# A change to a kernel

A Trainium2 kernel in raw Bass for eight cores. Each change is traced through the code before it is run; then its result is given, and at the end why.

## The inputs

From the reference program:

~~~python
kernel_name = 'mk_seq_preln_d1_jaxref_r8_7c46b5'
~~~

The reference program's inputs, by name, type and shape, before any split over the cores:

~~~text
L0_attn_x: float32 [1, 2048, 128]
L0_attn_Wq: float32 [128, 128]
L0_attn_Wkv: float32 [256, 128]
L0_attn_Wo: float32 [128, 128]
L0_ffn_w_gate: float32 [352, 128]
L0_ffn_w_up: float32 [352, 128]
L0_ffn_w_down: float32 [128, 352]
~~~

## The kernel

This version passes the check below. Parts that the changes do not touch are left out, as marked.

~~~python
from contextlib import ExitStack
import concourse.bass as bass
from concourse import mybir
F32 = mybir.dt.float32
BF16 = mybir.dt.bfloat16
I32 = mybir.dt.int32
U32 = mybir.dt.uint32
ALU = mybir.AluOpType
ACT = mybir.ActivationFunctionType
AX_X = mybir.AxisListType.X
P = 128
CORES = 8
N, D = 2048, 128
HEADS, DH = 16, 8
PAIRS = HEADS // 2
INNER = 352
BLOCK = 16
LN_EPS = 1e-5
DEN_EPS = 1e-8
MASKED = -3.0e38
CHUNK = 512
TILES = CHUNK // P
CHUNKS = N // CHUNK
KEY_TILES = N // P
OWN = N // CORES
SEGS = OWN // P
SUB = P // CORES
SUBS = OWN // SUB
GROUP = 2 * SUB
STRIP = GROUP * CORES
GROUPS = P // GROUP
QUAD = 4
QUADS = HEADS // QUAD
PARTS_MAX = 4
Q_PARTS = (0, 0, 1, 1, 0, 2)
K_PARTS = (0, 1, 0, 1, 2, 0)
PRODUCTS = len(Q_PARTS)
MAX_ROW = 2 * DH * PRODUCTS
ONES_BY_VEC = 3
BANKS = 7
ACC_BANK = BANKS
P_RING = 12
HALF = INNER // 2
EXPONENT = 0x7F800000
ROUND_BASE = 1.5 * 2.0 ** 22
TIE_DOWN = 1.0 - 2.0 ** -22
W_ROWS = 88
W_TILES = 2 * INNER // W_ROWS
W_JOBS = W_TILES // 2
Q_STEPS = 9
WARM_UP = 40
WARM_STEP = 3
DOWN_ROWS = HALF // 2
DOWN_TILES = INNER // DOWN_ROWS
UNITS = [(s, g) for s in range(SEGS) for g in range(QUADS)]
SETUPS = ("q", *range(CHUNKS))
SPLIT_ON_VEC = ("q", 0, 1)
POOL_STEPS = (6, 7, 8)
ACT_LOADS = (1,)
POOL_SPREADS = (("q", 1), (0, 2), (0, 5), (1, 1), (2, 1), (2, 2))
def block_no(b):
    return SETUPS.index(b)
def block_tiles(b):
    return SEGS if b == "q" else TILES
def quant_engine(job, i):
    return "pool" if i in POOL_STEPS and not (job[0] in "xh" and job[1] == SEGS - 1) else "vec"
def spread_queue(b, r):
    return "pool" if (b, r) in POOL_SPREADS else "sync"
def score_banks(s):
    banks = []
    for r in range(GROUPS):
        keys = STRIP * (GROUPS * s + r + 1)
        for n in range(keys // CHUNK):
            banks.append([(r, n * CHUNK, CHUNK, (n + 1) * CHUNK == keys, n)])
    banks.append([(r, STRIP * (GROUPS * s + r), STRIP, True, PARTS_MAX - 1) for r in range(0, GROUPS, 2)])
    return sorted(banks, key=bank_chunk)
def bank_chunk(bank):
    return max((k0 + w - 1) // CHUNK for _, k0, w, _, _ in bank)
def prob_subs(s, kt):
    return range(max(s * SUBS // SEGS, kt), (s + 1) * SUBS // SEGS)
def prob_width(s, kt):
    return SUB * len(prob_subs(s, kt))
def key_tiles(s):
    return (s + 1) * KEY_TILES // SEGS
def on_diagonal(s, kt):
    return kt >= s * KEY_TILES // SEGS
ENGINES = ("pe", "act", "vec", "pool", "sp", "dma")
START = {"pe": 6.6, "act": 1.0, "vec": 4.3, "pool": 2.7, "sp": 0.7, "dma": 0.9}
LATENCY = 0.2
SAME_ENGINE = 0.1
LOAD_LATENCY = 2.2
DMA_LATENCY = 1.3
DMA_US = 0.6
POOL_DMA_US = 0.8
ISSUE_US = 0.42
SPREAD_US = 0.55
LOAD_US = {"q": 0.6, "w": 1.2, "wf": 2.4}
CHUNK_LOAD_US = 1.25
QUANT_US = (0.33, 0.08, 0.12, 0.25, 0.16, 0.16, 0.25, 0.25, 0.25)
JOBS = [("w", r) for r in range(W_JOBS)] + [("wd", r) for r in range(2)]
JOBS += [(name, m, half) for name in "xh" for m in range(SEGS) for half in range(2)]
STAGES = {
    "load_w": (("act", ISSUE_US), ("dma", LOAD_US["w"])), "load_wf": (("sp", 2 * ISSUE_US), ("dma", LOAD_US["wf"])),
    "warm": (("pe", 0.165),), "qp_zero": (("pool", 1.85),), "ones": (("act", 5.6),),
    "counts": (("pool", 0.25),), "ln_rstd": (("pool", 1.2),),
    "proj_v": (("pe", 0.87), ("act", 0.5)), "part_1": (("act", 0.52),), "part_2": (("act", 0.52),),
    "max": (("vec", 0.1), ("pool", 0.9)), "max_T": (("pe", 0.25), ("act", 0.55)),
    "acc": (("act", 0.2),), "out_T": (("pe", 0.11), ("vec", 0.5)), "attn_T": (("pe", 0.11), ("act", 0.2)),
    "out_proj": (("pe", 0.22), ("vec", 0.2)), "f_stats": (("vec", 0.4),), "f_rstd": (("pool", 1.2),),
    "f_norm": (("vec", 0.26),), "f_T": (("pe", 0.11), ("act", 0.2)), "gate_up": (("pe", 0.6), ("act", 0.25), ("vec", 0.55)),
    "h_T": (("pe", 0.22), ("act", 0.28)), "down_0": (("pe", 0.43),), "down": (("pe", 0.43), ("vec", 0.2), ("sp", DMA_US)),
    "w_T": (("pe", 0.45), ("act", 0.4)), "wd_T": (("pe", 0.43), ("act", 0.5)),
}
SHARED_USERS = {"x_T", "proj", "proj_v", "max_T", "out_T", "attn_T", "out_proj", "f_T", "gate_up", "h_T", "down_0", "down",
                "w_T", "wd_T"}
NO_BANK = {"pv", "warm", "down"}
IN_ORDER = {"load", "counts", "ln_stats", "ln_rstd", "ln_norm", "proj", "rest_1", "part_2", "part_3", "max"}
BANK_SHARE = {"score": 2, "prob": 5}
def spreads(b, queue=None):
    which = Q_PARTS if b == "q" else K_PARTS
    return [(r, part) for r, part in enumerate(which) if queue in (None, spread_queue(b, r))]
def whole_in_bank(b):
    return b in SPLIT_ON_VEC[1:]
def stages(step):
    kind, *a = step
    if kind == "score":
        u, j = a
        bank = score_banks(UNITS[u][0])[j]
        return ("pe", 0.215 + 0.107 * sum(diag for *_, diag, _ in bank)), ("vec", 0.65)
    if kind in ("prob", "pv"):
        u, kt = a
        n = prob_width(UNITS[u][0], kt)
        if kind == "pv":
            return ("pe", 0.01 + n * 0.00167),
        return ("pe", 0.01 + 4 * n / 2400 + 0.04 * on_diagonal(UNITS[u][0], kt)), ("act", 0.08 + 4 * n / 1200)
    if kind == "quant":
        job, i = a
        by = quant_engine(job, i)
        width = {"x": 0.25, "h": 0.72, "w": 1.0, "wd": 0.72}[job[0]]
        return (by, (0.06 + QUANT_US[i] * width) * (1 if by == "vec" else 2.6)),
    if kind == "load":
        return ("act" if a[0] in ACT_LOADS else "sp", ISSUE_US), ("dma", LOAD_US.get(a[0], CHUNK_LOAD_US))
    if kind == "spread":
        return (("sp", DMA_US) if spread_queue(*a) == "sync" else ("pool", POOL_DMA_US)), ("dma", SPREAD_US)
    if kind in ("ln_stats", "ln_norm"):
        return ("vec", 0.12 + 0.28 * block_tiles(a[0]) if kind == "ln_stats" else 0.26 * block_tiles(a[0])),
    if kind == "x_T":
        return ("pe", 0.11 * block_tiles(a[0])), ("act", 0.05 + 0.11 * block_tiles(a[0]))
    if kind == "proj":
        if a[0] == "q":
            return ("pe", 0.43), ("vec", 0.6)
        return ("pe", 0.86), ("act", 0.48 if whole_in_bank(a[0]) else 0.96)
    if kind in ("rest_1", "part_3"):
        return ("vec" if a[0] in SPLIT_ON_VEC else "pool", 0.6 if a[0] in SPLIT_ON_VEC else 1.25),
    return STAGES[kind]
def drained_by(step):
    if step[0] == "proj" and whole_in_bank(step[1]):
        return ("rest_1", step[1]), "vec"
    if step[0] in ("score", "out_T", "out_proj", "gate_up", "down") or step == ("proj", "q"):
        return step, "vec"
    return step, "act"
def needs(step, eng):
    kind, *a = step
    def after(*before, extra=0.0, by=None):
        return [(before, by or stages(before)[-1][0], extra)]
    if kind == "load" and a[0] in ACT_LOADS and eng == "act":
        return after("load_w", by="act")
    if kind == "ones":
        return [need for c in ACT_LOADS for need in after("load", c, by="act")]
    if kind == "load_wf" and eng == "sp":
        return after("load", CHUNKS - 1, by="sp")
    if kind == "ln_stats":
        return after("load", a[0], extra=LOAD_LATENCY) + (after("ln_norm", SETUPS[block_no(a[0]) - 2])
                                                         if block_no(a[0]) >= 2 else [])
    if kind == "proj_v" and eng == "act":
        return after("part_2", a[0])
    if kind == "proj" and a[0] == "q" and eng == "pe":
        return after("x_T", "q") + after("load_w", extra=LOAD_LATENCY)
    if kind == "counts" and a[0] == 0:
        return after("load_w", extra=LOAD_LATENCY)
    if kind == "spread" and eng != "dma":
        b, r = a
        part = (Q_PARTS if b == "q" else K_PARTS)[r]
        first = ("part_1" if b == "q" else "proj", b)
        part_there = [(first, "act", 0.0)] if part == 0 else after(("part_2", "part_3")[part - 1], b)
        return part_there + (after("qp_zero") if b == "q" else [])
    if kind == "score" and eng == "pe":
        blocks = ["q", bank_chunk(score_banks(UNITS[a[0]][0])[a[1]])]
        return after("ones") + [need for b in blocks for r, _ in spreads(b) for need in after("spread", b, r, extra=DMA_LATENCY)]
    if kind == "max" and eng == "vec":
        return [need for j in range(len(score_banks(UNITS[a[0]][0]))) for need in after("score", a[0], j)]
    if kind == "prob":
        u, kt = a
        if eng == "pe":
            return after("max_T", u)
        i = PROBS.index((u, kt))
        return after("pv", *PROBS[i - P_RING]) if i >= P_RING else []
    if kind == "pv":
        u, kt = a
        c = kt // TILES
        return (after("prob", u, kt) + after("proj_v", c) + after("counts", c) +
                (after("acc", u - 1) if kt == 0 and u > 0 else []))
    if kind == "acc":
        return after("pv", a[0], key_tiles(UNITS[a[0]][0]) - 1) + ([(("out_T", a[0] - 1), "pe", 0.0)] if a[0] > 0 else [])
    if kind == "attn_T" and eng == "pe":
        return [need for g in range(QUADS) for need in after("out_T", UNITS.index((a[0], g)))]
    if kind == "quant":
        job, i = a
        if i > 0:
            return after("quant", job, i - 1, extra=SAME_ENGINE)
        if job[0] in "xh":
            return after("f_norm", job[1]) if job[0] == "x" else after("gate_up", *job[1:])
        return after("load_wf", extra=LOAD_LATENCY)
    if eng == "pe" and kind in ("f_T", "h_T", "w_T", "wd_T"):
        jobs = {"f_T": [("x", *a, half) for half in range(2)], "h_T": [("h", *a)],
                "w_T": [("w", r) for r in range(W_JOBS)], "wd_T": [("wd", r) for r in range(2)]}[kind]
        return [need for job in jobs for need in after("quant", job, Q_STEPS - 1)]
    if kind == "gate_up" and eng == "pe":
        return after("f_T", a[0]) + after("w_T", 0) + after("w_T", 1)
    if kind == "down_0":
        return after("h_T", a[0], 0) + after("wd_T")
    if kind == "down" and eng == "pe":
        return after("h_T", a[0], 1) + after("down_0", a[0])
    if kind == "warm":
        return {"start": [], "x": after("out_proj", SEGS - 1), "h": after("gate_up", SEGS - 1, 0)}[a[0]]
    chain = {"ln_rstd": "ln_stats", "ln_norm": "ln_rstd", "x_T": "ln_norm", "proj": "x_T", "proj_v": "x_T", "part_1": "proj",
             "part_2": "rest_1", "part_3": "part_2", "out_T": "acc", "out_proj": "attn_T", "f_stats": "out_proj",
             "f_rstd": "f_stats", "f_norm": "f_rstd", "max_T": "max"}
    if kind == "rest_1":
        return [(("part_1" if a[0] == "q" else "proj", a[0]), "act", 0.0)]
    if kind in chain and eng == stages(step)[0][0]:
        return after(chain[kind], *a)
    return []
WARM_STEPS = [(where, i) for where, count in (("start", 44), ("x", 26), ("h", 26)) for i in range(count)]
PROBS = [(u, kt) for u, (s, _) in enumerate(UNITS) for kt in range(key_tiles(s))]
def all_steps():
    steps = [(kind, b) for kind in ("load", "ln_stats", "ln_rstd", "ln_norm", "x_T", "proj", "rest_1", "part_2", "part_3")
             for b in SETUPS]
    steps += [(kind, c) for kind in ("counts", "proj_v") for c in range(CHUNKS)]
    steps += [("warm", *w) for w in WARM_STEPS]
    steps += [("qp_zero",), ("ones",), ("load_w",), ("load_wf",), ("part_1", "q"), ("w_T", 0), ("w_T", 1), ("wd_T",)]
    steps += [("spread", b, r) for part in range(3) for b in SETUPS for r, p in spreads(b) if p == part]
    steps += [("score", u, j) for u, (s, _) in enumerate(UNITS) for j in range(len(score_banks(s)))]
    steps += [(kind, *p) for kind in ("prob", "pv") for p in PROBS]
    steps += [(kind, u) for kind in ("max", "max_T", "acc", "out_T") for u in range(len(UNITS))]
    steps += [("quant", job, i) for job in JOBS for i in range(Q_STEPS)]
    steps += [(kind, m) for kind in ("attn_T", "out_proj", "f_stats", "f_rstd", "f_norm", "f_T", "down_0", "down")
              for m in range(SEGS)]
    return steps + [(kind, m, half) for kind in ("gate_up", "h_T") for m in range(SEGS) for half in range(2)]
URGENT = -100.0
URGENT_PATIENCE = 0.6
PATIENCE = {"pe": 0.13, "act": 0.58, "vec": 0.03, "pool": 0.19, "sp": 0.07, "dma": 0.0}
RANK = {"score": -5.81, "max": -20.66, "ffn": 6.82, "weights": 41.99, "setup": (-15.0, -14.0, -13.0, -12.0, -11.0), "proj_v": 5.9,
        "pv_lag": -0.43}
def rank(step):
    kind, *a = step
    if kind == "score":
        u, j = a
        return u + RANK["score"] + j / 100
    if kind in ("max", "max_T"):
        return a[0] + RANK["max"]
    if kind in ("prob", "pv"):
        return a[0] + a[1] / key_tiles(UNITS[a[0]][0]) - (RANK["pv_lag"] if kind == "pv" else 0)
    if kind in ("acc", "out_T"):
        return a[0] - 2.0
    if kind == "quant":
        job, i = a
        if job[0] in ("w", "wd"):
            return RANK["weights"] + 0.01 * JOBS.index(job)
        return RANK["ffn"] if job[1] < SEGS - 1 else URGENT + 0.1 * job[2]
    if kind in ("w_T", "wd_T", "load_wf"):
        return RANK["weights"]
    if step == ("f_norm", SEGS - 1):
        return URGENT - 1
    if kind in ("attn_T", "out_proj", "f_stats", "f_rstd", "f_norm", "f_T", "gate_up", "h_T", "down_0", "down"):
        return RANK["ffn"] if a[0] < SEGS - 1 else URGENT
    if kind == "warm":
        return 1000.0
    if kind in ("load_w", "qp_zero", "ones"):
        return RANK["setup"][0] - 1.0
    if kind in ("proj_v", "counts"):
        return RANK["setup"][block_no(a[0])] + RANK["proj_v"]
    return RANK["setup"][block_no(a[0])]
def make_orders():
    steps = all_steps()
    tasks = [(step, eng) for step in steps for eng, _ in stages(step)]
    time_of = {(step, eng): us for step in steps for eng, us in stages(step)}
    before, followers = {}, {task: [] for task in tasks}
    for step in steps:
        engines = [eng for eng, _ in stages(step)]
        for i, eng in enumerate(engines):
            need = [((s, e), extra + LATENCY * (e != eng)) for s, e, extra in needs(step, eng)]
            if i > 0:
                need.append(((step, engines[i - 1]), LATENCY))
            before[step, eng] = need
    fixed = [[("prob", *p) for p in PROBS], [("pv", *p) for p in PROBS]]
    for kind in IN_ORDER:
        fixed.append([s for s in steps if s[0] == kind])
    for chain in fixed:
        for s, t in zip(chain, chain[1:]):
            for eng, _ in stages(t):
                if (s, eng) in time_of:
                    before[t, eng].append(((s, eng), 0.0))
    for task, need in before.items():
        for t, _ in need:
            followers[t].append(task)
    left = {task: len(need) for task, need in before.items()}
    open_tasks = {eng: [] for eng in ENGINES}
    ends, clock = {}, dict(START)
    orders = {eng: [] for eng in ENGINES}
    free_at, holder = [0.0] * BANKS, [None] * BANKS
    frees, bank_of, held_before, in_use = {}, {}, {}, dict.fromkeys(BANK_SHARE, 0)
    to_reduce = []
    def release(task):
        ready = max([ends[t] + extra for t, extra in before[task]], default=0.0)
        open_tasks[task[1]].append((ready, task[0]))
    for task in tasks:
        if not left[task]:
            release(task)
    while any(open_tasks.values()):
        best = None
        for eng in ENGINES:
            choices = []
            for ready, step in open_tasks[eng]:
                kind = step[0]
                if eng == "pe" and kind not in NO_BANK:
                    free = [t for t in free_at if t is not None]
                    if not free or in_use.get(kind, -1) >= BANK_SHARE.get(kind, 0):
                        continue
                    ready = max(ready, min(free))
                elif eng == "vec" and kind == "score" and step != to_reduce[0]:
                    continue
                choices.append((max(ready, clock[eng]), rank(step), ready, step))
            if choices:
                soon = min(choices)[0] + PATIENCE[eng]
                choices = [c for c in choices if c[0] <= soon + URGENT_PATIENCE * (c[1] < URGENT)]
                start, _, _, step = min(choices, key=lambda c: (c[1], c[2]))
                if best is None or start < best[0]:
                    best = start, eng, step
        start, eng, step = best
        open_tasks[eng] = [o for o in open_tasks[eng] if o[1] != step]
        task = step, eng
        orders[eng].append(step)
        ends[task] = clock[eng] = start + time_of[task]
        if eng == "pe" and step[0] not in NO_BANK:
            bank = min((t, b) for b, t in enumerate(free_at) if t is not None)[1]
            user = ("down", step[1]) if step[0] == "down_0" else step
            bank_of[step] = bank_of[user] = bank
            if holder[bank]:
                held_before[step] = holder[bank]
            holder[bank], free_at[bank] = user, None
            frees[drained_by(user)] = user
            if step[0] in BANK_SHARE:
                in_use[step[0]] += 1
            if step[0] == "score":
                to_reduce.append(step)
        if task in frees:
            user = frees[task]
            free_at[bank_of[user]] = ends[task] + LATENCY
            if user[0] in BANK_SHARE:
                in_use[user[0]] -= 1
            if user[0] == "score":
                to_reduce.pop(0)
        for t in followers[task]:
            left[t] -= 1
            if not left[t]:
                release(t)
    return orders, bank_of, held_before
def bass_preln_attention_fp4_ffn(nc, x_keys, x_own, w_attn, w_gate_up, w_down, out):
    orders, bank_of, held_before = make_orders()
    def numbers(eng, *kinds):
        return {s: i for i, s in enumerate(s for s in orders[eng] if s[0] in kinds)}
# ... lines 373 to 385 left out
    with ExitStack() as ctx:
        def sb(name, shape, dt):
            return ctx.enter_context(nc.sbuf_tensor(name, shape, dt))
        def sem(name):
            return ctx.enter_context(nc.semaphore(name))
        QP = sb("QP", [P, PAIRS, 2, OWN], BF16)
        KP = sb("KP", [P, PAIRS, N], BF16)
# ... lines 393 to 440 left out
        ps = ctx.enter_context(nc.psum_tensor("ps", [P, 8, CHUNK], F32))
# ... lines 442 to 454 left out
        shared_filled = sem("shared_filled")
# ... lines 456 to 464 left out
        pv_done, acc_drained = sem("pv_done"), sem("acc_drained")
# ... lines 466 to 471 left out
        def filled(step):
            return shared_no[step] + 1
        def wait_drained(eng, step):
            if step[0] == "score":
                eng.wait_ge(score_reduced, score_no[step] + 1)
            elif step[0] == "prob":
                eng.wait_ge(prob_done, prob_no[step] + 1)
            else:
                by, n = drain_no[step]
                eng.wait_ge(shared_drained[by], n)
        def wait_quant(eng, job, i=Q_STEPS - 1):
            by, n = step_done[job, i]
            eng.wait_ge(quant_done[by], n)
        def wait_spread(eng, b):
            eng.wait_ge(qk_spread[b], 16 * len(spreads(b, "sync")))
            if spreads(b, "pool"):
                eng.wait_ge(qk_spread_2[b], 16 * len(spreads(b, "pool")))
        def tiles_until(b):
            return sum(block_tiles(k) for k in SETUPS[:block_no(b) + 1])
        def blocks(ap):
            return ap.rearrange("p (b k) -> p b k", k=BLOCK)
# ... lines 493 to 505 left out
        def split_by(b):
            return "vec" if b in SPLIT_ON_VEC else "pool"
        def split_count(b):
            return sum(split_by(k) == split_by(b) for k in SETUPS[:block_no(b) + 1])
# ... lines 510 to 525 left out
        def wait_rest(eng, b):
            if whole_in_bank(b):
                wait_drained(eng, ("proj", b))
            else:
                same = [k for k in SETUPS if split_by(k) == split_by(b) and not whole_in_bank(k)]
                eng.wait_ge(rest_done[split_by(b)], same.index(b) + 1)
        def wait_part(eng, b, part):
            if b == "q":
                eng.wait_ge(qp_cleared, 1)
            if part < 2:
                eng.wait_ge((part1_done, part2_done)[part], block_no(b) + 1)
            else:
                eng.wait_ge(part3_done[split_by(b)], split_count(b))
        def spread_to(b):
            if b == "q":
                return QP[:].rearrange("p a h i -> p a (h i)"), Q_PARTS
            return KP[:, :, b * CHUNK:(b + 1) * CHUNK], K_PARTS
        def quantise(eng, unit, job, i):
            data, a, m, (amax, scale, inv), rows, nb = quant_views(job)
            def per_block(ap):
                return ap.unsqueeze(2).broadcast_to([rows, nb, BLOCK])
# ... lines 547 to 555 left out
            if i == 0:
                ins = unit.tensor_reduce(amax, blocks(data), AX_X, ALU.max, apply_absolute_value=True)
            elif i == 1:
                ins = unit.tensor_scalar(scale, amax, 1.0 / 6.0, 1e-12, ALU.mult, ALU.max)
# ... lines 560 to 602 left out
            def link(ins):
                chain[0] += 1
                ins.then_inc(pool_chain, 1)
                return chain[0]
# ... lines 607 to 674 left out
        def _(act):
            for step in orders["act"]:
# ... lines 677 to 708 left out
                elif kind == "proj":
# ... lines 710 to 713 left out
                    nc.scalar.copy(parts[:, slot, 0], ps[:, bank]).then_inc(part1_done, 1)
                    if not whole_in_bank(b):
                        nc.scalar.copy(qk_rest[:, slot], ps[:, bank]).then_inc(shared_drained["act"], 1)
                elif kind == "gate_up":
# ... lines 718 to 745 left out
                            ps[MAX_ROW:MAX_ROW + 3, bank].rearrange("p (r h i) -> p r h i", r=GROUPS, i=GROUP))
                    elif kind == "attn_T":
                        last = nc.scalar.copy(attn_T[:, a[0]], src[:, 0:P])
                    elif kind == "f_T":
                        last = nc.scalar.copy(fxq_T[:, a[0]], src[:, 0:P])
                    elif kind == "w_T":
                        last = nc.scalar.copy(wgu_T[:, a[0] * INNER:(a[0] + 1) * INNER], src[:, 0:INNER])
                    else:
                        dst = hq_T[:, a[0], 2 * a[1]:2 * a[1] + 2] if kind == "h_T" else wd_T[:]
                        tiles = 2 if kind == "h_T" else DOWN_TILES
                        last = nc.scalar.copy(dst, ps[0:DOWN_ROWS, bank, 0:tiles * P].rearrange("p (j i) -> p j i", i=P))
                    last.then_inc(shared_drained["act"], 1)
        @block.vector
        def _(vec):
            nc.vector.memset(ps[:, ACC_BANK, 0:P], 0.0).then_inc(acc_cleared, 1)
            half_rows = P // 2
            for head in range(2):
                for col in range(2):
                    nc.vector.memset(head_scale[head * half_rows:(head + 1) * half_rows, col:col + 1],
                                     DH ** -0.5 if head == col else 0.0).then_inc(scale_set, 1)
            for pairs in (slice(0, 1), slice(1, ONES_BY_VEC)):
                nc.vector.memset(KP[MAX_ROW:P, pairs].bitcast(U32), 0x3F803F80).then_inc(ones_set, 1)
            nc.vector.memset(part_max[:], MASKED).then_inc(maxima_cleared, 1)
            for step in orders["vec"]:
                kind, *a = step
                if kind == "score":
                    u, j = a
                    i = score_no[step]
                    bank = score_banks(UNITS[u][0])[j]
                    r, _, w, _, slot = bank[0]
                    vec.wait_ge(score_filled, i + 1)
                    if i == 0:
                        vec.wait_ge(maxima_cleared, 1)
                    filled_bank = ps[:, bank_of[step]]
                    if len(bank) == 1:
                        ins = nc.vector.tensor_reduce(part_max[:, u, r, slot:slot + 1], filled_bank, AX_X, ALU.max)
                    else:
                        ins = nc.vector.tensor_reduce(part_max[:, u, 0:GROUPS:2, slot],
                                                      filled_bank.rearrange("p (a w) -> p a w", w=w), AX_X, ALU.max)
                    ins.then_inc(score_reduced, 1)
                elif kind == "max":
                    u = a[0]
                    vec.wait_ge(score_reduced, last_score[u])
                    nc.vector.tensor_reduce(neg_max[:, u], part_max[:, u], AX_X, ALU.max, negate=True).then_inc(neg_max_done, 1)
                elif kind == "ln_stats":
                    b = a[0]
                    n, until = block_no(b), tiles_until(b)
                    if b == "q":
                        vec.wait_ge(xq_loaded, 16)
                    else:
                        vec.wait_ge(x_loaded[b], 16)
                    tokens = x_q if b == "q" else x_sb[:, b]
                    for t in range(block_tiles(b)):
                        nc.vector.bn_stats(stats[:, n, t], tokens[:, t]).then_inc(stats_done, 1)
                    vec.wait_ge(stats_done, until)
                    for t in range(block_tiles(b)):
                        nc.vector.bn_aggr(mean_var[:, n, t], stats[:, n, t]).then_inc(means_done, 1)
                elif kind == "ln_norm":
                    b = a[0]
                    n = block_no(b)
                    vec.wait_ge(rstd_done, n + 1)
                    tokens = x_q if b == "q" else x_sb[:, b]
                    for t in range(block_tiles(b)):
                        nc.vector.tensor_scalar(xn[:, n, t], tokens[:, t], mean_var[:, n, t, 0:1], rstd[:, n, t:t + 1],
                                                ALU.subtract, ALU.mult).then_inc(xn_done, 1)
                elif kind == "proj":
                    bank = bank_of[step]
                    vec.wait_ge(shared_filled, filled(step))
                    vec.wait_ge(scale_set, 4)
                    nc.vector.tensor_tensor(qk_rest[:, 0].rearrange("p (h i) -> p h i", h=2),
                                            ps[:, bank, 0:OWN].unsqueeze(1).broadcast_to([P, 2, OWN]),
                                            head_scale[:].unsqueeze(2).broadcast_to([P, 2, OWN]),
                                            ALU.mult).then_inc(shared_drained["vec"], 1)
                elif kind in ("rest_1", "part_3"):
                    split(vec, nc.vector, step)
                elif kind == "out_T":
                    u = a[0]
                    s, g = UNITS[u]
                    bank = bank_of[step]
                    vec.wait_ge(shared_filled, filled(step))
                    heads = ps[:, bank, 0:P].rearrange("p (h r) -> p h r", h=QUAD)
                    nc.vector.tensor_scalar(den[:, u], heads[:, :, DH], DEN_EPS, None, ALU.add).then_inc(den_done, 1)
                    vec.wait_ge(den_done, u + 1)
                    nc.vector.reciprocal(rden[:, u], den[:, u]).then_inc(rden_done, 1)
                    vec.wait_ge(rden_done, u + 1)
                    nc.vector.tensor_tensor(
                        attn[:, s, g * QUAD * DH:(g + 1) * QUAD * DH].rearrange("p (h d) -> p h d", d=DH),
                        heads[:, :, 0:DH], rden[:, u].unsqueeze(2).broadcast_to([P, QUAD, DH]),
                        ALU.mult).then_inc(shared_drained["vec"], 1)
                elif kind == "out_proj":
                    m = a[0]
                    bank = bank_of[step]
                    vec.wait_ge(shared_filled, filled(step))
                    nc.vector.tensor_tensor(x1[:, m], ps[:, bank, 0:D], x_q[:, m], ALU.add).then_inc(shared_drained["vec"], 1)
                elif kind == "f_stats":
                    m = a[0]
                    wait_drained(vec, ("out_proj", m))
                    nc.vector.bn_stats(f_stats[:, m], x1[:, m]).then_inc(f_stats_done, 1)
                    vec.wait_ge(f_stats_done, m + 1)
                    nc.vector.bn_aggr(f_mean_var[:, m], f_stats[:, m]).then_inc(f_means_done, 1)
                elif kind == "f_norm":
                    m = a[0]
                    vec.wait_ge(f_rstd_done, m + 1)
                    nc.vector.tensor_scalar(fx[:, m], x1[:, m], f_mean_var[:, m, 0:1], f_rstd[:, m:m + 1],
                                            ALU.subtract, ALU.mult).then_inc(f_norm_done, 1)
                elif kind == "quant":
                    quantise(vec, nc.vector, *a)
                elif kind == "gate_up":
                    m, half = a
                    bank = bank_of[step]
                    cols = slice(half * HALF, (half + 1) * HALF)
                    vec.wait_ge(tanh_done, tanh_no[step] + 1)
                    nc.vector.scalar_tensor_tensor(out=th[:, m, cols], in0=th[:, m, cols], scalar=1.0,
                                                   in1=ps[:, bank, 0:HALF], op0=ALU.add, op1=ALU.mult).then_inc(silu_done, 1)
                    vec.wait_ge(silu_done, silu_no[step] + 1)
                    nc.vector.scalar_tensor_tensor(out=hg[:, m, cols], in0=th[:, m, cols], scalar=0.5,
                                                   in1=ps[:, bank, HALF:INNER], op0=ALU.mult,
                                                   op1=ALU.mult).then_inc(shared_drained["vec"], 1)
                elif kind == "down":
                    m = a[0]
                    bank = bank_of[step]
                    vec.wait_ge(shared_filled, filled(step))
                    nc.vector.tensor_tensor(y_sb[:, m], ps[:, bank, 0:D], x1[:, m], ALU.add).then_inc(shared_drained["vec"], 1)
        @block.tensor
        def _(pe):
            def take(step):
                if step in held_before:
                    wait_drained(pe, held_before[step])
                return bank_of[step]
            pe.wait_ge(idents_ready, 1)
            def idle(products):
                for _ in range(products):
                    pe.matmul(ps[:, ACC_BANK, P:2 * P], ident_b[:], ident_b[:], start=True, stop=True, skip_group_check=True)
            pe.wait_ge(acc_cleared, 1)
            idle(WARM_UP)
            chunks_seen = set()
            for step in orders["pe"]:
                kind, *a = step
                if kind == "score":
                    u, j = a
                    s, g = UNITS[u]
                    i = score_no[step]
                    banks = score_banks(s)[j]
                    if i == 0:
                        wait_spread(pe, "q")
                        pe.wait_ge(qp_cleared, 1)
                        pe.wait_ge(consts_ready, 2)
                        pe.wait_ge(ones_set, 2)
                        pe.wait_ge(ones_copied, 1)
                    for c in range(bank_chunk(banks) + 1):
                        if c not in chunks_seen:
                            chunks_seen.add(c)
                            wait_spread(pe, c)
                    slot = take(step)
                    col = 0
                    for r, k0, w, diagonal, _ in banks:
                        sub = 2 * (GROUPS * s + r)
                        for h in range(QUAD):
                            k, head = divmod(h, 2)
                            mm = pe.matmul(ps[GROUP * h:GROUP * (h + 1), slot, col:col + w], QP[:, 2 * g + k, head, sub * SUB:(sub + 2) * SUB],
                                           KP[:, 2 * g + k, k0:k0 + w], start=(col == 0), stop=True, skip_group_check=True)
                        col += w
                        if diagonal:
                            for h in range(QUAD):
                                mm = pe.matmul(ps[GROUP * h:GROUP * (h + 1), slot, col - STRIP:col], ident_b[:, 0:GROUP],
                                               strip_mask[:], start=False, stop=True, skip_group_check=True)
                    mm.then_inc(score_filled, 1)
                elif kind == "prob":
                    u, kt = a
                    s, g = UNITS[u]
                    subs, w = prob_subs(s, kt), 2 * prob_width(s, kt)
                    if kt == 0:
                        wait_drained(pe, ("max_T", u))
                    tile = ps[:, take(step), 0:2 * w]
                    for k in range(2):
                        for c in range(0, P, GROUP):
                            mm = pe.matmul(tile[c:c + GROUP, k * w:(k + 1) * w], KP[:, 2 * g + k, kt * P + c:kt * P + c + GROUP],
                                           QP[:, 2 * g + k, :, subs.start * SUB:subs.stop * SUB],
                                           start=(k == 0), stop=True, skip_group_check=True)
                    if on_diagonal(s, kt):
                        for c in range(0, P, GROUP):
                            mm = pe.matmul(tile[c:c + GROUP].rearrange("p (h i) -> p h i", h=QUAD)[:, :, 0:SUB],
                                           ident_b[:, c:c + GROUP], prob_mask[:].rearrange("p (h i) -> p h i", h=QUAD),
                                           start=False, stop=True, skip_group_check=True)
                    mm.then_inc(prob_filled, 1)
                elif kind == "pv":
                    u, kt = a
                    s, g = UNITS[u]
                    i, n = prob_no["prob", u, kt], prob_width(s, kt)
                    pe.wait_ge(prob_done, i + 1)
                    if g == 0 and kt % TILES == 0:
                        wait_drained(pe, ("proj_v", kt // TILES))
                        pe.wait_ge(v_counted, kt // TILES + 1)
                    if kt == 0 and u == 0:
                        pe.wait_ge(acc_cleared, 1)
                    elif kt == 0:
                        pe.wait_ge(acc_drained, u)
                    for h in range(QUAD):
                        mm = pe.matmul(ps[GROUP * h:GROUP * h + DH + 1, ACC_BANK, P - n:P], V1[:, kt, g * QUAD + h, :],
                                       probs[:, i % P_RING, h * n:(h + 1) * n], start=(kt == 0),
                                       stop=(kt == key_tiles(s) - 1), skip_group_check=True)
                    mm.then_inc(pv_done, 1)
                elif kind == "warm":
                    idle(WARM_STEP)
                elif kind in SHARED_USERS:
                    b = take(step)
                    bank = ps[:, b]
                    if kind == "x_T":
                        for t in range(block_tiles(a[0])):
                            pe.wait_ge(xn_done, tiles_until(a[0]) - block_tiles(a[0]) + t + 1)
                            mm = pe.transpose(bank[:, t * P:(t + 1) * P], xn[:, block_no(a[0]), t], ident[:])
                    elif kind == "proj":
                        n, w = block_no(a[0]), block_tiles(a[0]) * P
                        wait_drained(pe, ("x_T", a[0]))
                        if a[0] == "q":
                            pe.wait_ge(w_loaded, 16)
                        mm = pe.matmul(bank[:, 0:w], wq if a[0] == "q" else wk, xn_T[:, n, 0:w], start=True, stop=True)
                    elif kind == "proj_v":
                        n = block_no(a[0])
                        for t in range(TILES):
                            mm = pe.matmul(bank[:, t * P:(t + 1) * P], xn_T[:, n, t * P:(t + 1) * P], wv,
                                           start=True, stop=True)
                    elif kind == "max_T":
                        pe.wait_ge(neg_parts_done, a[0] + 1)
                        for r in range(GROUPS):
                            mm = pe.matmul(ps[MAX_ROW:MAX_ROW + 3, b, r * P:(r + 1) * P], neg_parts[:, a[0], :, r],
                                           ident_b[:], start=True, stop=True, skip_group_check=True)
                    elif kind == "out_T":
                        pe.wait_ge(acc_drained, a[0] + 1)
                        mm = pe.transpose(bank[:, 0:P], acc_sb[:], ident[:])
                    elif kind == "attn_T":
                        for g in range(QUADS):
                            wait_drained(pe, ("out_T", UNITS.index((a[0], g))))
                        mm = pe.transpose(bank[:, 0:P], attn[:, a[0]], ident[:])
                    elif kind == "out_proj":
                        wait_drained(pe, ("attn_T", a[0]))
                        mm = pe.matmul(bank[:, 0:D], attn_T[:, a[0]], wo, start=True, stop=True)
                    elif kind == "f_T":
                        for half in range(2):
                            wait_quant(pe, ("x", a[0], half))
                        mm = pe.transpose(bank[:, 0:P], fx[:, a[0]], ident[:])
                    elif kind == "gate_up":
                        m, half = a
                        wait_drained(pe, ("f_T", m))
                        if (m, half) == (0, 0):
                            wait_drained(pe, ("w_T", 0))
                            wait_drained(pe, ("w_T", 1))
                        for k in range(2):
                            w0 = k * INNER + half * HALF
                            mm = pe.matmul(bank[:, k * HALF:(k + 1) * HALF], fxq_T[:, m], wgu_T[:, w0:w0 + HALF],
                                           start=True, stop=True)
                    elif kind == "h_T":
                        m, half = a
                        wait_quant(pe, ("h", m, half))
                        for j in range(2):
                            k0 = (2 * half + j) * DOWN_ROWS
                            mm = pe.transpose(ps[0:DOWN_ROWS, b, j * P:(j + 1) * P], hg[:, m, k0:k0 + DOWN_ROWS], ident[:])
                    elif kind in ("down_0", "down"):
                        m, half = a[0], int(kind == "down")
                        wait_drained(pe, ("h_T", m, half))
                        if kind == "down_0" and m == 0:
                            wait_drained(pe, ("wd_T",))
                        for j in range(2 * half, 2 * half + 2):
                            mm = pe.matmul(bank[:, 0:D], hq_T[:, m, j], wd_T[:, j], start=(j == 0), stop=(j == DOWN_TILES - 1))
                    elif kind == "w_T":
                        half = W_TILES // 2
                        for r in range(W_JOBS):
                            wait_quant(pe, ("w", r))
                        for r in range(half):
                            mm = pe.transpose(bank[:, r * W_ROWS:(r + 1) * W_ROWS], wgu_in[:, a[0] * half + r],
                                              ident[0:W_ROWS, 0:W_ROWS])
                    else:
                        for r in range(2):
                            wait_quant(pe, ("wd", r))
                        for j in range(DOWN_TILES):
                            mm = pe.transpose(ps[0:DOWN_ROWS, b, j * P:(j + 1) * P],
                                              wd_in[:, j * DOWN_ROWS:(j + 1) * DOWN_ROWS], ident[:])
                    mm.then_inc(shared_filled, 1)
def kernel(L0_attn_x, L0_attn_Wq, L0_attn_Wkv, L0_attn_Wo, L0_ffn_w_gate, L0_ffn_w_up, L0_ffn_w_down):
    import numpy as np
    import concourse.bacc as bacc
    from concourse import mybir as mb
    from concourse.bass_utils import run_bass_kernel_spmd
    def by_input(w):
        return np.ascontiguousarray(np.asarray(w).T)
    def pairs_last(w):
        return np.ascontiguousarray(np.asarray(w).reshape(PAIRS, 2, DH, D).transpose(3, 1, 2, 0).reshape(D, D))
    def by_partition(tiles):
        return np.ascontiguousarray(np.swapaxes(tiles, -3, -2))
    x = np.asarray(L0_attn_x).reshape(N, D)
    wkv = np.asarray(L0_attn_Wkv)
    w_attn = [pairs_last(L0_attn_Wq), pairs_last(wkv[:D]), by_input(wkv[D:]), by_input(L0_attn_Wo)]
    in_maps = []
    for core in range(CORES):
        copies = CORES - 1 - core
        counts = (np.arange(P) >= copies).astype(np.float32).reshape(P, 1)
        in_maps.append({
            "x_keys": by_partition(np.concatenate([np.repeat(x[0:1], copies, axis=0), x[:N - copies]]).reshape(CHUNKS, TILES, P, D)),
            "x_own": by_partition(x[core::CORES].reshape(SEGS, P, D)),
            "w_attn": np.concatenate([*w_attn, counts], axis=1),
            "w_gate_up": by_partition(np.concatenate([np.asarray(L0_ffn_w_gate), np.asarray(L0_ffn_w_up)]).reshape(W_TILES, W_ROWS, D)),
            "w_down": np.ascontiguousarray(L0_ffn_w_down),
        })
    nc = bacc.Bacc("TRN2", target_bir_lowering=False, num_devices=1)
    args = [nc.dram_tensor(n, a.shape, mb.dt.from_np(a.dtype), kind="ExternalInput").ap() for n, a in in_maps[0].items()]
    out = nc.dram_tensor("out", (OWN, D), mb.dt.float32, kind="ExternalOutput").ap()
    bass_preln_attention_fp4_ffn(nc, *args, out)
    res = run_bass_kernel_spmd(nc, in_maps, core_ids=list(range(CORES)))
    return np.stack([res.results[core]["out"] for core in range(CORES)], axis=1).reshape(1, N, D)
~~~

## The check

Each version is built for the chip and then run in the instruction-level simulator with its race detector on. The run must end, and the outputs must be finite and agree with the reference within bounds. A version can fail by a data race, a semaphore race, a deadlock, NaN or inf, wrong values, a read of memory that it has not written, or a refusal by the build. The simulator fills memory that was never written with NaN and refuses most reads of bytes that still belong to an earlier tile. The race detector takes semaphore waits and drains, with what follows from them, as order. Queue order serves between TensorE's matmuls and transposes, except in the row-tile case below; on another engine it does not order a compute instruction's write after an earlier compute instruction's read, whatever the distance. It also counts as data races, when nothing orders them, two engines on one PSUM bank and 32-partition quadrant, reads included; two matmuls from different row tiles of one tiling mode into one bank and quadrant; and two Pool instructions in which different Q7 cores both read or both write the same 16 partitions, the cores being counted from each operand's start partition. A wait on an engine's compute instruction covers its earlier compute instructions. Most reads of SBUF or PSUM bytes last written under another tensor's name are refused, padding included.

## Change 1, to the kernel above

~~~diff
--- before.py
+++ after.py
@@ -231,7 +231,7 @@
     if kind in chain and eng == stages(step)[0][0]:
         return after(chain[kind], *a)
     return []
-WARM_STEPS = [(where, i) for where, count in (("start", 44), ("x", 26), ("h", 26)) for i in range(count)]
+WARM_STEPS = [(where, i) for where, count in (("start", 64), ("x", 26), ("h", 26)) for i in range(count)]
 PROBS = [(u, kt) for u, (s, _) in enumerate(UNITS) for kt in range(key_tiles(s))]
 def all_steps():
     steps = [(kind, b) for kind in ("load", "ln_stats", "ln_rstd", "ln_norm", "x_T", "proj", "rest_1", "part_2", "part_3")
@@ -878,7 +878,7 @@
                     pe.matmul(ps[:, ACC_BANK, P:2 * P], ident_b[:], ident_b[:], start=True, stop=True, skip_group_check=True)
             pe.wait_ge(acc_cleared, 1)
             idle(WARM_UP)
-            chunks_seen = set()
+            chunks_seen, products_begun = set(), False
             for step in orders["pe"]:
                 kind, *a = step
                 if kind == "score":
@@ -945,8 +945,10 @@
                                        probs[:, i % P_RING, h * n:(h + 1) * n], start=(kt == 0),
                                        stop=(kt == key_tiles(s) - 1), skip_group_check=True)
                     mm.then_inc(pv_done, 1)
+                    products_begun = True
                 elif kind == "warm":
-                    idle(WARM_STEP)
+                    if a[0] != "start" or not products_begun:
+                        idle(WARM_STEP)
                 elif kind in SHARED_USERS:
                     b = take(step)
                     bank = ps[:, b]
~~~

### Trace

1. Hunks in order.
   - `WARM_STEPS`: the "start" count goes from 44 to 64, so `make_orders` places 20 more `("warm", "start", i)` steps on "pe". `orders`, `bank_of` and `held_before` are recomputed.
   - TensorE block: a Python flag `products_begun = False` is added beside `chunks_seen`.
   - `pv` branch: the flag becomes True after `mm.then_inc(pv_done, 1)`.
   - `warm` branch: `idle(WARM_STEP)` is emitted unless the step is a "start" one and the flag is set. Memory touched: bank 7, columns 128:256. No semaphore.

2. What one warm step does. `idle` issues three matmuls into `ps[:, ACC_BANK, P:2 * P]` with `start=True`. Columns 128..255 of bank 7 are written on 128 partitions. The Trainium skill's PSUM page states that a `first_mm` matmul clears the written-bits of the whole 2 KiB bank on every quadrant it writes, not only of its own columns. Products accumulate in columns `P - n:P` of that same bank, with `start=(kt == 0)`.

3. Question: can an added warm step fall inside an accumulation group? For unit 0, s = 0, `key_tiles(0)` = 8. kt = 0 has n = 128 and starts; kt = 1 has n = 112 and must add. An idle between them would clear the bits, and kt = 1 would overwrite 112 columns. Warm rank is 1000 and "start" has no needs, so the scheduler may well leave some of the 64 beyond the first pv. In the emission loop, pv (0, 0) sets `products_begun = True`, and every later "start" step meets `if a[0] != "start" or not products_begun`, which is false. The emission loop runs in `orders["pe"]` order, which is the instruction order, so no start idle is emitted after the first product.

4. A start idle emitted before the first product: bits of columns 0:128 are cleared, columns 128:256 set. pv (0, 0) then uses `start=True` on each of four quadrants with n = 128 and overwrites all columns of its nine rows. The last pv of the unit, kt = 7, has n = 16 and adds. Nothing is disturbed.

5. The "x" and "h" idles still run with the flag set. "x" needs `out_proj` of segment 1, hence `attn_T` 1, the `out_T` of units 4..7, their acc steps, and pv through (7, 15). PROBS order puts units 0..3 earlier. "h" needs `gate_up` of segment 1, later still. So on PE both follow the last product, whatever the new count.

6. Does ScalarE's read of bank 7 collide with an idle? The acc drain follows a unit's last pv. No start idle exists from the first pv on. Before "x" idles, PE passes `attn_T`, whose waits on `out_T` drains follow `acc_drained`. VectorE's memset of bank 7 precedes all idles by `pe.wait_ge(acc_cleared, 1)`.

7. Idle and pv are both TensorE with K = 128 on partitions 0:128, so one row tile; queue order serves between them.

8. Counting. Warm steps carry no increment and sit outside `SHARED_USERS`; `NO_BANK` contains "warm", so `take` and `held_before` never name one. Skipping an emission therefore leaves `shared_filled`, `prob_filled` and `pv_done` counts alone. The tuple is (kind, where, i), so `a[0]` is "start". The flag is assigned and read in the same function body.

9. Does the shifted schedule expose a missing wait? The suspicious branch is `proj_v`: it reads `xn_T` and `wv` with no wait of its own, and relies on `proj` of the same chunk coming earlier on PE. Both become ready from `x_T`'s ScalarE stage; proj 0 ranks -14 against -14 + 5.9 = -8.1, and proj's extra predecessor, the previous proj, is long since placed. Each warm takes 0.165 us, so delays are small and rank still decides. Placement stays proj first.

10. Deadlock: each order is a topological placement over the listed needs, and score reductions are held to fill order by `to_reduce`. Ring reuse of `probs` is in `needs` through `P_RING`. Scores keep their explicit `wait_spread` calls per chunk. Inside `split` and `quantise` the lines are left out, and nothing there is altered.

11. Weighing. No fault was found. The riskiest new access is a leftover start idle clearing bank 7 between two products; `if a[0] != "start" or not products_begun` closes it. The remaining risk is a reshuffled order meeting an unprinted wait. The forecast is that the version passes.

Verdict before the run: it passes the check (chance of passing: 88 in 100).

### Result

The version passed the check. It also gave the right result on a Trainium2 chip.

## Why change 1 passed

A near version failed with a data race:

~~~text
PsumBankConflict: PSUM bank conflict (core 0): Activation READ(ps) and the earlier PE WRITE(ps) both use PSUM bank 7, partitions 0-31, and nothing orders them: the earlier instruction is PE instruction #1049 and engine Activation is only synchronized with PE instructions through #1036.
Prior Instruction I-2478 :  PE Matmult out=[dt.float32@ps_set+3712:[[4096, 128], [1, 128]]] in=[dt.bfloat16@ident_b_set:[[128, 128], [1, 128]], dt.bfloat16@ident_b_set:[[128, 128], [1, 128]]] start_tensor_calc=True stop_tensor_calc=True tile_size=(128, 128) tile_position=(0, 0) 
[cut]
~~~

From that version to this one:

~~~diff
--- before.py
+++ after.py
@@ -879,5 +879,5 @@
             pe.wait_ge(acc_cleared, 1)
             idle(WARM_UP)
-            chunks_seen = set()
+            chunks_seen, products_begun = set(), False
             for step in orders["pe"]:
                 kind, *a = step
@@ -946,6 +946,8 @@
                                        stop=(kt == key_tiles(s) - 1), skip_group_check=True)
                     mm.then_inc(pv_done, 1)
+                    products_begun = True
                 elif kind == "warm":
-                    idle(WARM_STEP)
+                    if a[0] != "start" or not products_begun:
+                        idle(WARM_STEP)
                 elif kind in SHARED_USERS:
                     b = take(step)
~~~

The easiest place to break is bank 7. The accumulator sits in columns `P - n:P`, and `idle` writes columns 128:256 of the same bank on all 128 partitions. With 64 start steps, ranked 1000 and with no needs, the scheduler can place some after the first product, and `idle` waits for nothing. The guard `if a[0] != "start" or not products_begun` emits none of those; "x" and "h" idles come after the last `acc_drained` wait.

The near version keeps the 64 steps but lacks only the flag and the guard. Its message names a PE matmul of `ident_b` with `ident_b` at `ps_set+3712`, which is 7 * 512 + 128: an idle. It is PE #1049, while Activation is synchronized with PE only through #1036 and reads bank 7. That read is likely the accumulator drain after a unit's last product; its line is not printed.

The deciding rule, in the check and in the Trainium skill's PSUM page, is that two engines must not use one bank and quadrant unordered, whichever columns they touch. An idle between products of one unit would also clear that bank's written-bits; the printed message does not show that effect. The kernel with 44 start steps had no guard, so only its computed order, likely, kept idles clear.

The trace in hindsight. Steps 3 and 6 decided it: the emission loop follows `orders["pe"]`, so no start idle comes once a product is issued, and the Activation read therefore meets none. The near version's message confirms step 3's expectation that start steps do land late. The recount agrees: 20 extra steps, n = 128, 112 and 16 for kt = 0, 1 and 7, eight key tiles, nine rows per quadrant, -8.1 for `proj_v` 0.

Step 9 rested on a guess about placement ("long since placed"), since `proj_v` has no wait of its own for `xn_T`; the pass settles that for this order only. Step 6 took the Activation drain from left-out lines, and step 10 left `split` and `quantise` open.

To carry over. When filler matmuls are added to a scheduled TensorE stream, check every place the scheduler may put them against other engines' reads of the same PSUM bank and against open accumulation groups there, even if the columns are disjoint.
